# A change to a kernel

A Trainium2 kernel in raw Bass for eight cores. Each change is traced through the code before it is run; then its result is given, and at the end why.

## The inputs

From the reference program:

~~~python
kernel_name = 'mk_prb_d1_jaxref_r8_ec6bf3'
_drawn_inputs = setup_inputs
def setup_inputs(seed: int=0):
    np.random.seed(seed)
    _w = jnp.asarray
    def _L0_attn_setup():
        import jax, jax.numpy as jnp
        import numpy as np
        import math
        EMB = 128
        HEADS = 16
        B, S = (2, 256)
        key = jax.random.key(seed)
        k_x, k_wq, k_bq, k_wu, k_bu = jax.random.split(key, 5)
        lim = 1.0 / math.sqrt(EMB)
        x = jax.random.normal(k_x, (B, S, EMB), dtype=jnp.float32)
        wq = jax.random.uniform(k_wq, (EMB, EMB), jnp.float32, -lim, lim)
        bq = jax.random.uniform(k_bq, (EMB,), jnp.float32, -lim, lim)
        wu = jax.random.uniform(k_wu, (EMB, EMB), jnp.float32, -lim, lim)
        bu = jax.random.uniform(k_bu, (EMB,), jnp.float32, -lim, lim)
        return {'x': x, 'wq': wq, 'bq': bq, 'wu': wu, 'bu': bu}
    _L0_attn_in = _L0_attn_setup()
    def _L0_ffn_setup():
        import jax, jax.numpy as jnp
        import numpy as np
        D_IN, D_HID = (128, 512)
        def _ternary(key, shape):
            return jax.random.randint(key, shape, -1, 2).astype(jnp.float32)
        def _tlin(x, w, s):
            return jnp.einsum('bsi,oi->bso', x, w) * s
        key = jax.random.key(seed)
        ks = jax.random.split(key, 12)
        inv = lambda fan: 1.0 / np.sqrt(fan).astype(np.float32)
        return {'x': jax.random.normal(ks[0], (4, 256, D_IN), dtype=jnp.float32), 'w1_w': _ternary(ks[1], (D_HID, D_IN)), 'w1_s': jax.random.uniform(ks[2], (D_HID,), dtype=jnp.float32) * inv(D_IN), 'w2_w': _ternary(ks[3], (D_HID, D_IN)), 'w2_s': jax.random.uniform(ks[4], (D_HID,), dtype=jnp.float32) * inv(D_IN), 'h1_w': _ternary(ks[5], (D_HID, D_HID)), 'h1_s': jax.random.uniform(ks[6], (D_HID,), dtype=jnp.float32) * inv(D_HID), 'h2_w': _ternary(ks[7], (D_HID, D_HID)), 'h2_s': jax.random.uniform(ks[8], (D_HID,), dtype=jnp.float32) * inv(D_HID), 'w3_w': _ternary(ks[9], (D_IN, D_HID)), 'w3_s': jax.random.uniform(ks[10], (D_IN,), dtype=jnp.float32) * inv(D_HID)}
    _L0_ffn_in = _L0_ffn_setup()
    _d = {'L0_attn_x': _L0_attn_in['x'], 'L0_attn_wq': _L0_attn_in['wq'], 'L0_attn_bq': _L0_attn_in['bq'], 'L0_attn_wu': _L0_attn_in['wu'], 'L0_attn_bu': _L0_attn_in['bu'], 'L0_ffn_w1_w': _L0_ffn_in['w1_w'], 'L0_ffn_w1_s': _L0_ffn_in['w1_s'], 'L0_ffn_w2_w': _L0_ffn_in['w2_w'], 'L0_ffn_w2_s': _L0_ffn_in['w2_s'], 'L0_ffn_h1_w': _L0_ffn_in['h1_w'], 'L0_ffn_h1_s': _L0_ffn_in['h1_s'], 'L0_ffn_h2_w': _L0_ffn_in['h2_w'], 'L0_ffn_h2_s': _L0_ffn_in['h2_s'], 'L0_ffn_w3_w': _L0_ffn_in['w3_w'], 'L0_ffn_w3_s': _L0_ffn_in['w3_s']}
    _x0 = _d['L0_attn_x']
    _d['L0_attn_x'] = jax.random.normal(jax.random.fold_in(jax.random.key(seed), 1), (32, 256, 128), dtype=_x0.dtype)
    del _x0
    return _d
def setup_inputs(seed=0):
    import zlib
    import numpy as np
    out = dict(_drawn_inputs(seed))
    spreads = {}
    factors = {}
    for name, (base, spread) in spreads.items():
        noise = np.random.default_rng([zlib.crc32(name.encode()), seed]).standard_normal(out[name].shape)
        drawn = base * np.exp(spread * noise) if base else spread * noise
        out[name] = jnp.asarray(drawn.astype(out[name].dtype))
    for name, factor in factors.items():
        out[name] = (out[name] * factor).astype(out[name].dtype)
    return out
~~~

## The kernel

This version passes the check below. Parts that the changes do not touch are left out, as marked.

~~~python
from contextlib import ExitStack
import numpy as np
import concourse.bass as bass
from concourse import mybir
from concourse.alu_op_type import AluOpType as ALU
F32 = mybir.dt.float32
F32R = mybir.dt.float32r
I32 = mybir.dt.int32
I16 = mybir.dt.int16
ACT = mybir.ActivationFunctionType
AX = mybir.AxisListType
CORES = 8
BATCH, SEQ, EMB, HID = 32, 256, 128, 512
TOKENS = BATCH * SEQ // CORES
P = 128
HEADS = 16
HD = EMB // HEADS
NJ = EMB // HD
POS = SEQ
BLOCK_TOK = SEQ // NJ
EPS = 1e-5
GELU_CUBE = 0.044715
GELU_SLOPE = float(np.sqrt(2.0 / np.pi))
SCORE_SCALE = 1.0 / float(np.sqrt(EMB))
TT = 512
TILES = TOKENS // TT
SUB = TT // P
SUBS = TOKENS // P
KB = HID // P
QUAD = 32
QUADS = P // QUAD
HALVES = QUAD // BLOCK_TOK
PARTS = QUAD // HD
CHUNKS = POS // P
GROUPS = SUBS * HALVES
PAIRS = NJ // CHUNKS
PAIR = CHUNKS * HD
UP = 0
# ... lines 39 to 41 left out
WCOLS = W3 + KB * P
SECTIONS = (UP, H1), (H1, H2), (H2, W3), (W3, WCOLS)
LOADS = (UP, UP + 2 * P), (UP + 2 * P, UP + 4 * P), (UP + 4 * P, H1), (H1, H2), (H2, W3), (W3, WCOLS)
UP_LOAD = 0, 1, 2, 2
SCALES, BIAS_U = 0, 4 * KB + 1
IDENT = BIAS_U + 1
SMALL_A = IDENT + P
WQ = SMALL_A
BIAS_Q = WQ + P
WU = BIAS_Q + P
SMALL = WU + P
LARGEST_EXPONENT = 60.0
E_RING = 3
UNITS = TILES * KB
UP_SLOTS = 3
SCORE_SLOTS = 3
WARM_UPS = 12
RING = 4
STORES = (0, 2), (2, 4), (4, 6), (6, 7), (7, 8)
def fast(nc, io, mem, sem, general):
    bank = mem["bank"]
# ... lines 63 to 66 left out
    q_full, v_flat, probs = mem["q_full"], mem["v_flat"], mem["probs"]
# ... lines 68 to 75 left out
    moved_slots = xn_hi[:], xn_lo[:], mid_hi[:, :, 0], mid_hi[:, :, 1]
    def keys(s):
        return moved_slots[s % RING][:, 0].rearrange("p (h c n) -> p h c n", h=HALVES, c=CHUNKS)
    def queries(s):
        return moved_slots[s % RING][:, 1].rearrange("p (h n) -> p h n", h=HALVES)
    def up_slot(k):
        return bank[:, 2 * (k % UP_SLOTS):2 * (k % UP_SLOTS) + 2]
    def hidden_bank(n):
        return bank[:, 7] if n == 2 * UNITS - 1 else bank[:, (4 + n) % 6]
    def score_slot(i):
        first = 2 * ((i + 1) % SCORE_SLOTS)
        return bank[:, first:first + 2]
    def sub_bank(s):
        return bank[:, 6 + s % 2]
    def weighted(s, h, c, g):
        return v_aug[:, s, g * HALVES + h].rearrange("p (v b) -> p b v", b=CHUNKS)[:, c]
    def flip_area(s):
        return sub_bank(s)[:, P:2 * P]
    def project_area(s):
        if s >= SUBS - 3:
            return bank[:, s - (SUBS - 3), 0:P]
        return sub_bank(s)[:, 2 * P:3 * P]
    with nc.Block() as block:
        @block.sync
        def _(sp):
            x = io["x"].rearrange("p (u s e) -> u p s e", u=TILES, s=SUB)
            def load_raw(n):
                first, end = LOADS[n]
                sp.dma_start(raw[:, first:end], io["weights"][:, first:end]).then_inc(sem[f"raw_loaded{n}"], 16)
            def move_turned(s):
                sp.wait_ge(sem["turned"], (CHUNKS + 1) * (s + 1))
                if s < 2:
                    sp.wait_ge(sem["up_done"], UNITS)
                elif s < RING:
                    sp.wait_ge(sem["hidden_done"], 2 * UNITS)
                else:
                    sp.wait_ge(sem["scores_done"], 2 * HALVES * (s - RING + 1))
                sp.dma_start(moved_slots[s % RING].bitcast(F32), turned[:, s % 2]).then_inc(sem[f"moved{s % RING}"], 16)
            def move_values(u):
                sp.wait_ge(sem["v_spread"], CHUNKS * (u + 1))
                if u == 0:
                    sp.wait_ge(sem["gated_high_done"], UNITS - 2)
                    sp.wait_ge(sem["gated_low_done"], UNITS - 2)
                    sp.wait_ge(sem["gated_low_pool"], 2)
                for n in range(P // BLOCK_TOK):
                    sp.dma_start(v_aug[:, u * SUB:(u + 1) * SUB, n, 0:PAIR], v_flat[n * BLOCK_TOK:(n + 1) * BLOCK_TOK, u].rearrange("t m s e -> t (m s) e")
                                 ).then_inc(sem[f"v_moved{u}"], 16)
            def store(first, end):
                if end > SUBS - 2:
                    sp.wait_ge(sem["tail_added"], end - (SUBS - 2))
                else:
                    sp.wait_ge(sem["attention_added"], end)
                sp.dma_start(io["out"][:, first * P:end * P], y_sum[:, first * P:end * P]).then_inc(sem["y_stored"], 16)
            sp.dma_start(x_nat[:, 0], x[0]).then_inc(sem["x_loaded0"], 16)
            sp.dma_start(mem["small"][:, 0:SMALL_A], io["small"][:, 0:SMALL_A]).then_inc(sem["small_a_loaded"], 16)
            sp.dma_start(x_nat[:, 1], x[1]).then_inc(sem["x_loaded1"], 16)
            load_raw(0)
            load_raw(1)
            load_raw(2)
            sp.wait_ge(sem["x_loaded0"], 16)
            load_raw(3)
            sp.dma_start(mem["small"][:, SMALL_A:SMALL], io["small"][:, SMALL_A:SMALL]).then_inc(sem["small_b_loaded"], 16)
            sp.dma_start(y_sum[:], io["xT"]).then_inc(sem["xT_loaded"], 16)
            load_raw(4)
            load_raw(5)
            for s in range(TILES):
                move_turned(s)
            for u in range(TILES):
                move_values(u)
            for s in range(TILES, SUBS):
                move_turned(s)
            for first, end in STORES:
                store(first, end)
            general["sync"](sp)
        @block.gpsimd
        def _(pool):
            pool.memset(mem["minus_half"][:], -0.5).then_inc(sem["const_set"], 1)
            pool.wait_ge(sem["const_set"], 1)
            def power(u):
                pool.wait_ge(sem["var_ready"], u + 1)
                nc.gpsimd.tensor_tensor(mem["rstd"][:, u], mem["var_eps"][:, u], mem["minus_half"][:], ALU.pow).then_inc(sem["rstd_ready"], 1)
            def round_up_weights(b):
                pool.wait_ge(sem[f"raw_loaded{UP_LOAD[b]}"], 16)
                at = UP + 2 * b * P
                nc.gpsimd.tensor_copy(w_hi[:, at:at + 2 * P], raw[:, at:at + 2 * P]).then_inc(sem["up_rounded"], 1)
            def round_weights(n):
                first, end = SECTIONS[n]
                pool.wait_ge(sem[f"raw_loaded{n + 2}"], 16)
                for at in range(first, end, HID):
                    if n == 1 and at == first + 3 * HID:
                        gated_high(1)
                        gated_low(1)
                    nc.gpsimd.tensor_copy(w_hi[:, at:at + HID], raw[:, at:at + HID]).then_inc(sem["w_rounded"], 1)
            def square_norms(u):
                pool.wait_ge(sem["q_added"], u + 1)
                q = q_full[:, u].rearrange("p s e -> p (s e)")
                nc.gpsimd.tensor_tensor(q_square[:, u], q, q, ALU.mult).then_inc(sem["squared"], 1)
                heads = q_square[:, u].rearrange("p (n d) -> p n d", d=HD)
                for step, half in enumerate((HD // 2, HD // 4, HD // 8)):
                    pool.wait_ge(sem["squared"], 4 * u + step + 1)
                    to = heads[:, :, 0:half] if half > 1 else mem["norms"][:, u * SUB * NJ:(u + 1) * SUB * NJ].unsqueeze(2)
                    nc.gpsimd.tensor_tensor(to, heads[:, :, 0:half], heads[:, :, half:2 * half], ALU.add).then_inc(sem["squared"], 1)
            def q_low(u):
                pool.wait_ge(sem["q_high_done"], u + 1)
                parts = q_parts[:, u].rearrange("p s j c d -> p (s j) c d")
                nc.gpsimd.tensor_tensor(parts[:, :, 1], q_full[:, u].rearrange("p s (j d) -> p (s j) d", d=HD), parts[:, :, 0].bitcast(F32),
                                        ALU.subtract).then_inc(sem["q_low_done"], 1)
            def gated_high(k):
                pool.wait_ge(sem["gated"], k + 1)
                nc.gpsimd.tensor_copy(up_hi[:, k // KB, k % KB], hf[:, k]).then_inc(sem["gated_high_pool"], 1)
            def gated_low(k):
                pool.wait_ge(sem["gated_high_pool"], k + 1)
                high, low = up_hi[:, k // KB, k % KB], up_lo[:, k // KB, k % KB]
                nc.gpsimd.tensor_tensor(low, hf[:, k], high.bitcast(F32), ALU.subtract).then_inc(sem["gated_low_pool"], 1)
            def set_ones():
                pool.wait_ge(sem["gated_high_done"], UNITS - 2)
                pool.wait_ge(sem["gated_low_done"], UNITS - 2)
                pool.wait_ge(sem["gated_low_pool"], 2)
                pool.memset(v_aug[:, :, :, PAIR:], 1.0).then_inc(sem["ones_set"], 1)
            power(0)
            round_up_weights(0)
            power(1)
            round_up_weights(2)
            round_up_weights(3)
            gated_high(0)
            gated_low(0)
            round_weights(1)
            round_weights(2)
            q_low(0)
            square_norms(0)
            q_low(1)
            square_norms(1)
            round_weights(3)
            set_ones()
            general["gpsimd"](pool)
        @block.vector
        def _(dve):
            dve.memset(mid_lo[:, 0, 0].bitcast(F32), 0.0).then_inc(sem["zeros_set"], 1)
            dve.memset(mem["ones_row"][:], 1.0).then_inc(sem["ones_ready"], 1)
            def statistics(u):
                dve.wait_ge(sem[f"x_loaded{u}"], 16)
                for s in range(SUB):
                    nc.vector.bn_stats(out=mem["stats"][:, u, s], in_=x_nat[:, u, s]).then_inc(sem["stats_done"], 1)
            def variance(u):
                dve.wait_ge(sem["stats_done"], SUB * (u + 1))
                for s in range(SUB):
                    nc.vector.bn_aggr(out=mem["moments"][:, u, s], in_=mem["stats"][:, u, s]).then_inc(sem["moments_done"], 1)
                dve.wait_ge(sem["moments_done"], SUB * (u + 1))
                nc.vector.tensor_scalar(mem["var_eps"][:, u], mem["moments"][:, u, :, 1], EPS, None, ALU.add).then_inc(sem["var_ready"], 1)
            def centre(s):
                dve.wait_ge(sem["moments_done"], s + 1)
                nc.vector.tensor_scalar(xn_nat[:, 0, s], x_nat[:, 0, s], mem["moments"][:, 0, s, 0:1], None, ALU.subtract).then_inc(sem["centred"], 1)
            def scale(s):
                dve.wait_ge(sem["rstd_ready"], 1)
                dve.wait_ge(sem["centred"], s + 1)
                nc.vector.tensor_scalar(xn_nat[:, 0, s], xn_nat[:, 0, s], mem["rstd"][:, 0, s:s + 1], None, ALU.mult).then_inc(sem["scaled"], 1)
            def normalise(u):
                dve.wait_ge(sem["moments_done"], SUB * (u + 1))
                dve.wait_ge(sem["rstd_ready"], u + 1)
                for s in range(SUB):
                    nc.vector.tensor_scalar(xn_nat[:, u, s], x_nat[:, u, s], mem["moments"][:, u, s, 0:1], mem["rstd"][:, u, s:s + 1],
                                            ALU.subtract, ALU.mult).then_inc(sem["normed"], 1)
            def xn_low(u):
                dve.wait_ge(sem["transposed"], u + 1)
                dve.wait_ge(sem["xn_hi_done"], u + 1)
                nc.vector.tensor_tensor(xn_lo[:, u], sub_bank(u), xn_hi[:, u].bitcast(F32), ALU.subtract).then_inc(sem["xn_lo_done"], 1)
            def add_bias_q(u):
                dve.wait_ge(sem["q_product"], u + 1)
                nc.vector.tensor_tensor(q_full[:, u], sub_bank(u).rearrange("p (s e) -> p s e", s=SUB),
                                        mem["bias_q"].unsqueeze(1).broadcast_to([P, SUB, P]), ALU.add).then_inc(sem["q_added"], 1)
            def gate(k):
                u, b = divmod(k, KB)
                dve.wait_ge(sem["silu_done"], k + 1)
                nc.vector.scalar_tensor_tensor(out=hf[:, k], in0=up_slot(k)[:, 1], scalar=scales[:, KB + b:KB + b + 1],
                                               in1=silu_out[:, k % UP_SLOTS], op0=ALU.mult, op1=ALU.mult).then_inc(sem["gated"], 1)
            def gated_low(k):
                dve.wait_ge(sem["gated_high_done"], k - 1)
                high, low = up_hi[:, k // KB, k % KB], up_lo[:, k // KB, k % KB]
                nc.vector.tensor_tensor(low, hf[:, k], high.bitcast(F32), ALU.subtract).then_inc(sem["gated_low_done"], 1)
            def hidden_low(n):
                layer, k = divmod(n, UNITS)
                high, low = (h[:, k // KB, k % KB] for h in hidden_out[layer])
                if n == 2 * UNITS - 2:
                    dve.wait_ge(sem["gelu_done"], n + 1)
                    nc.vector.tensor_copy(high, hidden_bank(n)).then_inc(sem["last_high_done"], 1)
                    dve.wait_ge(sem["last_high_done"], 1)
                else:
                    dve.wait_ge(sem["high_done"], n + 1)
                nc.vector.tensor_tensor(low, hidden_bank(n), high.bitcast(F32), ALU.subtract).then_inc(sem["low_done"], 1)
# ... lines 265 to 275 left out
            def late_parts():
                half_x, inner = o_tok[:, 0], o_tok[:, 1]
                high, low = up_hi[:, TILES - 1, KB - 1], up_lo[:, TILES - 1, KB - 1]
                dve.wait_ge(sem["late_tanh"], 1)
                nc.vector.scalar_tensor_tensor(out=inner, in0=inner, scalar=1.0, in1=half_x, op0=ALU.add, op1=ALU.mult).then_inc(sem["late_steps"], 1)
                dve.wait_ge(sem["late_steps"], 5)
                nc.vector.tensor_copy(high, inner).then_inc(sem["late_steps"], 1)
                dve.wait_ge(sem["late_steps"], 6)
                nc.vector.tensor_tensor(low, inner, high.bitcast(F32), ALU.subtract).then_inc(sem["low_done"], 1)
            def judge_weights(n):
                first, end = SECTIONS[n]
                dve.wait_ge(sem[f"raw_loaded{n + 2}"], 16)
                if n == 0:
                    dve.wait_ge(sem["raw_loaded0"], 16)
                    dve.wait_ge(sem["raw_loaded1"], 16)
                low_halves = raw[:, first:end].bitcast(I16).rearrange("p (w two) -> p w two", two=2)[:, :, 0]
                nc.vector.tensor_reduce(out=mem["low_bits"][:, n:n + 1], in_=low_halves, axis=AX.X, op=ALU.max, apply_absolute_value=True
                                        ).then_inc(sem["weights_judged"], 1)
            def worst_low_bits():
                dve.wait_ge(sem["weights_judged"], len(SECTIONS))
                nc.vector.tensor_reduce(out=mem["largest"][:, 1:2], in_=mem["low_bits"][:], axis=AX.X, op=ALU.max).then_inc(sem["worst_ready"], 1)
            def largest_norms():
                dve.wait_ge(sem["squared"], 4 * TILES)
                nc.vector.tensor_reduce(out=mem["largest"][:, 0:1], in_=mem["norms"][:], axis=AX.X, op=ALU.max).then_inc(sem["largest_done"], 1)
            def peak_score():
                dve.wait_ge(sem["largest_flipped"], 1)
                nc.vector.tensor_reduce(out=mem["peak"][:, 0:1], in_=flip_area(0)[0:1], axis=AX.X, op=ALU.max).then_inc(sem["peak_done"], 1)
            def shift():
                dve.wait_ge(sem["peak_spread"], 1)
                nc.vector.tensor_scalar(mem["shift"][:], project_area(0)[:, 0:1], -SCORE_SCALE, None, ALU.mult).then_inc(sem["shift_ready"], 1)
# ... lines 306 to 315 left out
                nc.vector.tensor_scalar(mem["flag"][:], parts[:, 1:2], -1.0, None, ALU.not_equal).then_inc(sem["flag_ready"], 1)
            def turn(s):
                src = q_parts[:, s // SUB, s % SUB].bitcast(F32)
                dve.wait_ge(sem["q_low_done"], s // SUB + 1)
                if s < 2:
                    dve.wait_ge(sem["transposed"], TILES)
                else:
                    dve.wait_ge(sem[f"moved{(s - 2) % RING}"], 16 * ((s - 2) // RING + 1))
                for c in range(CHUNKS):
                    nc.vector.transpose(turned[:, s % 2, 0].rearrange("p (h c t m) -> p c m h t", h=HALVES, c=CHUNKS, m=PAIRS)[:, c],
                                        src.rearrange("p (m b) c d -> p b m (c d)", b=CHUNKS)[:, c].unsqueeze(2).broadcast_to([P, PAIRS, 2, 2 * HD])).then_inc(sem["turned"], 1)
                nc.vector.transpose(turned[:, s % 2, 1].rearrange("p (h j t) -> p j h t", h=HALVES, j=NJ),
                                    src.unsqueeze(3).broadcast_to([P, NJ, 2, 2, HD])).then_inc(sem["turned"], 1)
            def turn_outputs(s):
                dve.wait_ge(sem["pv_done"], HALVES * (s + 1))
                nc.vector.transpose(o_tok[:, s % 2], sub_bank(s)).then_inc(sem["o_turned"], 1)
                by_head = o_tok[:, s % 2].rearrange("p (j v) -> p j v", v=QUAD)
                dve.wait_ge(sem["o_turned"], s + 1)
                nc.vector.reciprocal(o_inv[:, s % 2], by_head[:, :, HD]).then_inc(sem["o_inverted"], 1)
                dve.wait_ge(sem["o_inverted"], s + 1)
                if s >= 2:
                    dve.wait_ge(sem["o_flipped"], s - 1)
                nc.vector.tensor_tensor(o_nat[:, s % 2].rearrange("p (j d) -> p j d", d=HD), by_head[:, :, 0:HD],
                                        o_inv[:, s % 2].unsqueeze(2).broadcast_to([P, NJ, HD]), ALU.mult).then_inc(sem["o_normed"], 1)
            def features_out(s):
                dve.wait_ge(sem["o_flipped"], s + 1)
                if s >= 2:
                    dve.wait_ge(sem["projected"], s - 1)
                nc.vector.tensor_copy(o_feat[:, 0, (s % 2) * P:(s % 2 + 1) * P], flip_area(s)).then_inc(sem["o_copied"], 1)
            def add_attention(s):
                dve.wait_ge(sem["projected"], s + 1)
                dve.wait_ge(sem["ff_added"], s // SUB + 1)
                to = y_sum[:, s * P:(s + 1) * P]
                nc.vector.scalar_tensor_tensor(out=to, in0=project_area(s), scalar=mem["bias_u"], in1=to, op0=ALU.add, op1=ALU.add
                                               ).then_inc(sem["attention_added"], 1)
            def add_feed_forward(u):
                dve.wait_ge(sem["down_done"], u + 1)
                dve.wait_ge(sem["xT_loaded"], 16)
                to = y_sum[:, u * TT:(u + 1) * TT]
                nc.vector.scalar_tensor_tensor(out=to, in0=sub_bank(u), scalar=scales[:, 4 * KB:4 * KB + 1], in1=to, op0=ALU.mult, op1=ALU.add
                                               ).then_inc(sem["ff_added"], 1)
# ... lines 357 to 398 left out
                    turn(2)
                if n == 13:
                    shift()
                    raise_flag()
                hidden_low(n)
            late_argument()
            add_feed_forward(0)
            late_parts()
            turn(3)
            add_feed_forward(1)
            for s in range(SUBS - 2):
                turn_outputs(s)
                if s == SUBS - 3:
                    ahead = dve.mark_branch_hint_location()
                    flag = general["flagged"](dve)
                features_out(s)
                if s + RING < SUBS:
                    turn(s + RING)
                add_attention(s)
            turn_outputs(SUBS - 2)
            turn_outputs(SUBS - 1)
            general["vector"](dve, flag, ahead)
        @block.scalar
        def _(act):
            def load_table(function):
                nc.scalar.activation(mem["table_row"][:], mem["ones_row"][0:1, 0:1], function).then_inc(sem["tables_loaded"], 1)
            def spread_values(u):
                act.wait_ge(sem["q_added"], u + 1)
                for c in range(CHUNKS):
                    nc.scalar.activation(v_flat[:, u].rearrange("p m s (d c) -> p c m s d", c=CHUNKS)[:, c], q_full[:, u].rearrange("p s (m c d) -> p c m s d", m=PAIRS, c=CHUNKS)[:, c],
                                         ACT.Identity).then_inc(sem["v_spread"], 1)
            def scale(s):
                act.wait_ge(sem["rstd_ready"], 1)
                act.wait_ge(sem["centred"], s + 1)
                nc.scalar.activation(xn_nat[:, 0, s], xn_nat[:, 0, s], ACT.Identity, scale=mem["rstd"][:, 0, s:s + 1]).then_inc(sem["scaled_act"], 1)
            def round_up_weights(b):
                act.wait_ge(sem[f"raw_loaded{UP_LOAD[b]}"], 16)
                at = UP + 2 * b * P
                nc.scalar.activation(w_hi[:, at:at + 2 * P], raw[:, at:at + 2 * P], ACT.Identity).then_inc(sem["up_rounded_act"], 1)
            def xn_high(u):
                act.wait_ge(sem["transposed"], u + 1)
                nc.scalar.activation(xn_hi[:, u], sub_bank(u), ACT.Identity).then_inc(sem["xn_hi_done"], 1)
            def xn_whole(u):
                act.wait_ge(sem["xn_lo_done"], u + 1)
                nc.scalar.activation(xn_full[:, u], sub_bank(u), ACT.Identity).then_inc(sem["xn_full_done"], 1)
            def silu(k):
                act.wait_ge(sem["up_done"], k + 1)
                if k >= UP_SLOTS:
                    act.wait_ge(sem["gated"], k - UP_SLOTS + 1)
                nc.scalar.activation(silu_out[:, k % UP_SLOTS], up_slot(k)[:, 0], ACT.Silu, scale=scales[:, k % KB:k % KB + 1]).then_inc(sem["silu_done"], 1)
            def gated_high(k):
                act.wait_ge(sem["gated"], k + 1)
                nc.scalar.activation(up_hi[:, k // KB, k % KB], hf[:, k], ACT.Identity).then_inc(sem["gated_high_done"], 1)
            def q_high(u):
                act.wait_ge(sem["q_added"], u + 1)
                nc.scalar.activation(q_parts[:, u].rearrange("p s j c d -> p (s j) c d")[:, :, 0], q_full[:, u].rearrange("p s (j d) -> p (s j) d", d=HD),
                                     ACT.Identity).then_inc(sem["q_high_done"], 1)
            def gelu(n):
                layer, k = divmod(n, UNITS)
                b = k % KB
                act.wait_ge(sem["hidden_done"], n + 1)
                nc.scalar.activation(hidden_bank(n), hidden_bank(n), ACT.Gelu, scale=scales[:, (2 + layer) * KB + b:(2 + layer) * KB + b + 1]
                                     ).then_inc(sem["gelu_done"], 1)
            def hidden_high(n):
                layer, k = divmod(n, UNITS)
                act.wait_ge(sem["gelu_done"], n + 1)
                if layer == 1:
                    act.wait_ge(sem["hidden_done"], UNITS)
                nc.scalar.activation(hidden_out[layer][0][:, k // KB, k % KB], hidden_bank(n), ACT.Identity).then_inc(sem["high_done"], 1)
            def exponents(n, half):
                act.wait_ge(sem["scores_done"], 2 * n + half + 1)
                if n == 0 and half == 0:
                    act.wait_ge(sem["shift_ready"], 1)
                if n >= E_RING and half == 0:
                    act.wait_ge(sem["pv_done"], n - E_RING + 1)
                nc.scalar.activation(probs[:, n % E_RING, half].rearrange("p g m -> p (g m)"), score_slot(2 * n + half).rearrange("p g n -> p (g n)"),
                                     ACT.Exp, bias=mem["shift"][:, 0:1], scale=SCORE_SCALE).then_inc(sem["exp_done"], 1)
            def late_tanh():
                act.wait_ge(sem["late_steps"], 4)
                nc.scalar.activation(o_tok[:, 1], o_tok[:, 1], ACT.Tanh, scale=2 * GELU_SLOPE).then_inc(sem["late_tanh"], 1)
            def last_features(s):
                act.wait_ge(sem["o_flipped"], s + 1)
                act.wait_ge(sem["projected"], s - 1)
                nc.scalar.activation(o_feat[:, 0, (s % 2) * P:(s % 2 + 1) * P], flip_area(s), ACT.Identity).then_inc(sem["tail_copied"], 1)
            def last_sums(s):
                act.wait_ge(sem["projected"], s + 1)
                nc.scalar.activation(y_sum[:, s * P:(s + 1) * P], project_area(s), ACT.Identity, bias=mem["bias_u"]).then_inc(sem["tail_added"], 1)
            def last_blocks():
                for s in (SUBS - 2, SUBS - 1):
                    last_features(s)
                    last_sums(s)
            act.wait_ge(sem["ones_ready"], 1)
            load_table(ACT.Silu)
            for s in range(SUB // 2, SUB):
                scale(s)
            xn_high(0)
            round_up_weights(1)
            for k in range(UNITS):
                silu(k)
                if k == 1:
                    xn_high(1)
                if KB <= k < 2 + KB:
                    gated_high(k - 2)
# ... lines 502 to 510 left out
                if n == 0:
                    xn_whole(1)
                if n == 3:
                    q_high(0)
                if n == 4:
                    q_high(1)
                if n == 5:
                    spread_values(0)
                if n == 6:
                    spread_values(1)
            act.wait_ge(sem["tables_loaded"], 2)
            load_table(ACT.Exp)
            for n in range(GROUPS):
                for half in range(2):
                    exponents(n, half)
                if n == 1:
                    late_tanh()
            general["scalar"](act, last_blocks)
        @block.tensor
        def _(pe):
            def warm_up(times, to):
                for _ in range(times):
                    nc.tensor.matmul(to, zeros[:, 0:P], zeros, start=True, stop=True)
            def flip_inputs(u):
                for s in range(SUB) if u else (0, 2, 1, 3):
                    if u:
                        pe.wait_ge(sem["normed"], s + 1)
                    elif s < SUB // 2:
                        pe.wait_ge(sem["scaled"], s + 1)
                    else:
                        pe.wait_ge(sem["scaled_act"], s - SUB // 2 + 1)
                    last = nc.tensor.transpose(sub_bank(u)[:, s * P:(s + 1) * P], xn_nat[:, u, s], mem["ident"])
                last.then_inc(sem["transposed"], 1)
            def q_product(u):
                if u == 0:
                    pe.wait_ge(sem["small_b_loaded"], 16)
                pe.wait_ge(sem["xn_full_done"], u + 1)
                pe.wait_ge(sem["xn_hi_done"], u + 1)
                pe.wait_ge(sem["xn_lo_done"], u + 1)
                for s in range(SUB):
                    last = nc.tensor.matmul(sub_bank(u)[:, s * P:(s + 1) * P], xn_full[:, u, s * P:(s + 1) * P], mem["wq"], start=True, stop=True)
                last.then_inc(sem["q_product"], 1)
            def up(k):
                u, b = divmod(k, KB)
# ... lines 555 to 562 left out
                for n, a in enumerate((xn_hi, xn_lo)):
                    if b == 0 and n == 1:
                        pe.wait_ge(sem["xn_lo_done"], u + 1)
                    for half in range(2):
                        at = UP + (2 * b + half) * P
                        last = nc.tensor.matmul(up_slot(k)[:, half], w_hi[:, at:at + P], a[:, u], start=(n == 0), stop=(n == 1))
                last.then_inc(sem["up_done"], 1)
            def hidden(n):
                layer, k = divmod(n, UNITS)
# ... lines 572 to 580 left out
                for i in range(KB):
# ... lines 582 to 590 left out
                    for part, h in enumerate((high, low)):
                        last = nc.tensor.matmul(hidden_bank(n), w_hi[:, at + i * HID:at + i * HID + P], h[:, u, i], start=(i == 0 and part == 0),
                                                stop=(i == KB - 1 and part == 1))
                last.then_inc(sem["hidden_done"], 1)
            def down(u):
                if u == 0:
                    pe.wait_ge(sem["w_rounded"], 2 * KB + 1)
                    pe.wait_ge(sem["shift_ready"], 1)
                else:
                    pe.wait_ge(sem["late_steps"], 1)
                for i in range(KB):
                    pe.wait_ge(sem["low_done"], UNITS + u * KB + i + 1)
                    for part, h in enumerate((up_hi, up_lo)):
                        last = nc.tensor.matmul(sub_bank(u), w_hi[:, W3 + i * P:W3 + (i + 1) * P], h[:, u, i], start=(i == 0 and part == 0),
                                                stop=(i == KB - 1 and part == 1))
                last.then_inc(sem["down_done"], 1)
            def flip_largest():
                pe.wait_ge(sem["largest_done"], 1)
                pe.wait_ge(sem["q_added"], 1)
                nc.tensor.transpose(flip_area(0)[0:1], mem["largest"][:, 0:1], mem["ident"]).then_inc(sem["largest_flipped"], 1)
            def spread_peak():
                pe.wait_ge(sem["peak_done"], 1)
                pe.wait_ge(sem["ones_ready"], 1)
                nc.tensor.matmul(project_area(0)[:, 0:1], mem["ones_row"][:], mem["peak"][:, 0:1], start=True, stop=True).then_inc(sem["peak_spread"], 1)
            def flip_worst():
                pe.wait_ge(sem["worst_ready"], 1)
                pe.wait_ge(sem["q_added"], 2)
                nc.tensor.transpose(flip_area(1)[0:1], mem["largest"][:, 1:2], mem["ident"]).then_inc(sem["worst_flipped"], 1)
            def scores(n, halves):
                s, h = divmod(n, HALVES)
                if h == 0:
                    pe.wait_ge(sem[f"moved{s % RING}"], 16 * (s // RING + 1))
                last = {}
                for c in range(CHUNKS):
                    for g in range(2 * halves[0], 2 * halves[-1] + 2):
                        rows = slice(g * QUAD, (g + 1) * QUAD)
                        to = score_slot(2 * n + g // 2)[:, g % 2, c * POS:(c + 1) * POS]
                        last = nc.tensor.matmul(to, keys(s)[rows, h, c], queries(s)[rows, h], start=True, stop=True)
                        if c == CHUNKS - 1 and g % 2 == 1:
                            last.then_inc(sem["scores_done"], 1)
            def weighted_values(n):
                s, h = divmod(n, HALVES)
                pe.wait_ge(sem["exp_done"], 2 * n + 2)
                if h == 0:
                    pe.wait_ge(sem[f"v_moved{s // SUB}"], 16 * (P // BLOCK_TOK))
                    if s == 0:
                        pe.wait_ge(sem["ones_set"], 1)
                    if s < 2:
                        pe.wait_ge(sem["ff_added"], s + 1)
                    elif s == SUBS - 1:
                        pe.wait_ge(sem["o_copied"], s - 1)
                    else:
                        pe.wait_ge(sem["attention_added"], s - 1)
                for c in range(CHUNKS):
                    for g in range(QUADS):
                        rows = slice(g * QUAD, (g + 1) * QUAD)
                        out = sub_bank(s)[rows].rearrange("p (j t) -> p j t", j=NJ)[:, :, h * BLOCK_TOK:(h + 1) * BLOCK_TOK]
                        last = nc.tensor.matmul(out, weighted(s, h, c, g), probs[:, n % E_RING, g // 2, g % 2, c * POS:(c + 1) * POS],
                                                start=(c == 0), stop=(c == CHUNKS - 1))
                last.then_inc(sem["pv_done"], 1)
            def flip_outputs(s):
                pe.wait_ge(sem["o_normed"], s + 1)
                nc.tensor.transpose(flip_area(s), o_nat[:, s % 2], mem["ident"]).then_inc(sem["o_flipped"], 1)
            def project(s):
                pe.wait_ge(sem["o_copied"], s + 1)
                if s == SUBS - 3:
                    pe.wait_ge(sem["exp_done"], 2 * GROUPS - 2)
                nc.tensor.matmul(project_area(s), mem["wu"], o_feat[:, 0, (s % 2) * P:(s % 2 + 1) * P], start=True, stop=True).then_inc(sem["projected"], 1)
            def old_sums(s):
                pe.wait_ge(sem["exp_done"], 2 * GROUPS)
                pe.wait_ge(sem["ff_added"], TILES)
                nc.tensor.matmul(project_area(s), mem["ident"], y_sum[:, s * P:(s + 1) * P], start=True, stop=False)
            def project_onto_sums(s):
                pe.wait_ge(sem["tail_copied"], s - (SUBS - 2) + 1)
                nc.tensor.matmul(project_area(s), mem["wu"], o_feat[:, 0, (s % 2) * P:(s % 2 + 1) * P], start=False, stop=True).then_inc(sem["projected"], 1)
            def last_blocks():
                project_onto_sums(SUBS - 2)
                flip_outputs(SUBS - 1)
                project_onto_sums(SUBS - 1)
            pe.wait_ge(sem["zeros_set"], 1)
            warm_up(WARM_UPS, bank[:, 3])
            pe.wait_ge(sem["small_a_loaded"], 16)
            flip_inputs(0)
            warm_up(2, bank[:, 3])
            for k in range(UNITS):
                up(k)
                if k == 1:
                    flip_inputs(1)
            for n in range(2 * UNITS - 1):
# ... lines 680 to 684 left out
                if n == 10:
                    flip_largest()
                if n == 12:
                    spread_peak()
                    flip_worst()
            pe.wait_ge(sem["low_done"], 14)
            scores(0, (0, 1))
            hidden(2 * UNITS - 1)
            pe.wait_ge(sem["low_done"], 15)
            pe.wait_ge(sem["exp_done"], 1)
            scores(1, (0, 1))
            down(0)
            for n in range(2, GROUPS):
                s, h = divmod(n, HALVES)
                if n == GROUPS - 2:
                    ahead = pe.mark_branch_hint_location()
                pe.wait_ge(sem["exp_done"], 2 * n - 1)
                scores(n, (0, 1))
                weighted_values(n - 2)
                if h == 0 and s >= 2:
                    flip_outputs(s - 2)
                if n == HALVES + 1:
                    down(1)
                if h == 1 and 2 <= s < SUBS - 1:
                    project(s - 2)
            project(SUBS - 3)
            weighted_values(GROUPS - 2)
            weighted_values(GROUPS - 1)
            flag = general["flagged"](pe)
            flip_outputs(SUBS - 2)
            old_sums(SUBS - 2)
            old_sums(SUBS - 1)
            general["tensor"](pe, flag, ahead, last_blocks)
def general_programs(nc, io, mem, sem):
    ring, pair, misc = mem["bank"][:, 0:4], mem["bank"][:, 4:6], mem["bank"][:, 6:8]
    xn, scales, y_sum = mem["xn_full"], mem["scales"], mem["y_sum"]
    raw = mem["raw"]
    hidden_a = mem["hf"][:].rearrange("p (u b) t -> p u b t", u=TILES)
    hidden_b = mem["probs"][:, 0:TILES].rearrange("p u i j t -> p u (i j) t")
    gate_out = mem["probs"][:, E_RING - 1, 0, 0]
    heads, values = mem["rows"][:, 0, 0].rearrange("p s e -> p (s e)").rearrange("p (h n) -> p h n", h=HALVES), mem["values"][:]
    row_probs, key_probs = (mem["probs"][:, 0, 0, half].rearrange("p (c k) -> p c k", c=CHUNKS) for half in range(2))
    o_tok, o_inv, o_nat, o_feat = mem["o_tok"][:, 0], mem["o_inv"][:, 0], mem["o_nat"][:, 0], mem["o_feat"][:, 0, 0:P]
# ... lines 728 to 731 left out
    def s_(name):
        return sem["general_" + name]
    def flagged(engine):
        engine.wait_ge(sem["flag_ready"], 1)
        return engine.value_load(mem["flag"][0:1, 0:1])
    def sync(sp):
        flag = flagged(sp)
        sp.wait_ge(sem["y_stored"], 16 * len(STORES))
        with sp.If(flag != 0):
            sp.dma_start(y_sum[:], io["xT"]).then_inc(s_("xT_loaded"), 16)
            sp.wait_ge(s_("attention_added"), SUBS)
            sp.dma_start(io["out"], y_sum[:]).then_inc(s_("stored"), 16)
            sp.wait_ge(s_("stored"), 16)
    def gpsimd(pool):
        flag = flagged(pool)
        pool.wait_ge(sem["pv_done"], GROUPS)
        with pool.If(flag != 0):
            pool.memset(values, 1.0).then_inc(s_("ones_set"), 1)
    def tensor(pe, flag, ahead, last_blocks):
        def up(k, u, b):
            if k >= 1:
                pe.wait_ge(s_("gated"), k)
            for half in range(2):
                at = UP + (2 * b + half) * P
                last = nc.tensor.matmul(ring[:, half], raw[:, at:at + P], xn[:, u], start=True, stop=True)
            last.then_inc(s_("up_done"), 1)
        def hidden(n, layer, u, b):
            if n == 0:
                pe.wait_ge(s_("gated"), len(units))
            else:
                pe.wait_ge(s_("gelu_done"), n)
            h, at = ((hidden_a, H1), (hidden_b, H2))[layer]
            for i in range(KB):
                last = nc.tensor.matmul(ring[:, 0], raw[:, at + i * HID + b * P:at + i * HID + (b + 1) * P], h[:, u, i],
                                        start=(i == 0), stop=(i == KB - 1))
            last.then_inc(s_("hidden_done"), 1)
        def down(u):
            pe.wait_ge(s_("gelu_done"), len(hidden_layers))
            for i in range(KB):
                last = nc.tensor.matmul(pair[:, u], raw[:, W3 + i * P:W3 + (i + 1) * P], hidden_a[:, u, i], start=(i == 0), stop=(i == KB - 1))
            last.then_inc(s_("down_done"), 1)
        def one_block(n, s, h, g):
            rows = slice(g * QUAD, g * QUAD + HD)
# ... lines 775 to 778 left out
            for c in range(CHUNKS):
                last = nc.tensor.matmul(ring[:, 2, c * HD:(c + 1) * HD], heads[rows, h, c * P:(c + 1) * P], mem["ident"][rows, rows], start=True, stop=True)
            last.then_inc(s_("v_done"), 1)
            if n >= 1:
                pe.wait_ge(s_("exp_done"), CHUNKS * n)
            for c in range(CHUNKS):
                last = nc.tensor.matmul(ring[:, 0, c * POS:(c + 1) * POS], heads[rows, h, c * P:(c + 1) * P], heads[rows, h], start=True, stop=True)
            last.then_inc(s_("scores_done"), 1)
            pe.wait_ge(s_("exp_done"), CHUNKS * (n + 1))
            if n >= 1:
                pe.wait_ge(s_("probs_out"), n)
            for key in range(CHUNKS):
                for c in range(CHUNKS):
                    at = key * POS + c * P
                    last = nc.tensor.transpose(ring[:, 1, at:at + P], row_probs[:, c, key * P:(key + 1) * P], mem["ident"])
            last.then_inc(s_("flipped"), 1)
            pe.wait_ge(s_("probs_out"), n + 1)
            pe.wait_ge(s_("v_out"), n + 1)
# ... lines 797 to 802 left out
        def project(s):
            pe.wait_ge(s_("o_normed"), s + 1)
            if s >= 1:
                pe.wait_ge(s_("o_copied"), s)
            nc.tensor.transpose(misc[:, 1, 0:P], o_nat, mem["ident"]).then_inc(s_("o_flipped"), 1)
            pe.wait_ge(s_("o_copied"), s + 1)
            if s >= 1:
                pe.wait_ge(s_("attention_added"), s)
            nc.tensor.matmul(ring[:, 3, 0:P], mem["wu"], o_feat, start=True, stop=True).then_inc(s_("projected"), 1)
        pe.br_eq(flag, 0, on_true="tensor_last", on_false="tensor_general").branch_hint(ahead)
# ... lines 813 to 830 left out
        flag = flagged(act)
        act.br_eq(flag, 0, on_true="scalar_last", on_false="scalar_general")
# ... lines 833 to 854 left out
        def gate(k, u, b):
            dve.wait_ge(s_("silu_done"), k + 1)
            nc.vector.scalar_tensor_tensor(out=hidden_a[:, u, b], in0=ring[:, 1], scalar=scales[:, KB + b:KB + b + 1], in1=gate_out,
                                           op0=ALU.mult, op1=ALU.mult).then_inc(s_("gated"), 1)
        def add_feed_forward(u):
            dve.wait_ge(s_("down_done"), u + 1)
            dve.wait_ge(s_("xT_loaded"), 16)
            to = y_sum[:, u * TT:(u + 1) * TT]
            nc.vector.scalar_tensor_tensor(out=to, in0=pair[:, u], scalar=scales[:, 4 * KB:4 * KB + 1], in1=to, op0=ALU.mult, op1=ALU.add
                                           ).then_inc(s_("ff_added"), 1)
        def turn_heads(s):
            if s >= 1:
                dve.wait_ge(s_("pv_done"), per_sub * s)
            src = mem["q_full"][:, s // SUB, s % SUB].rearrange("p (j d) -> p j d", d=HD).unsqueeze(2).broadcast_to([P, NJ, PARTS, HD])
            nc.vector.transpose(heads.rearrange("p h (j t) -> p j h t", j=NJ), src).then_inc(s_("heads_turned"), 1)
# ... lines 870 to 893 left out
            nc.vector.tensor_copy(o_feat, misc[:, 1, 0:P]).then_inc(s_("o_copied"), 1)
# ... lines 895 to 899 left out
        dve.br_eq(flag, 0, on_true="vector_end", on_false="vector_general").branch_hint(ahead)
# ... lines 901 to 913 left out
SEMS = ("x_loaded0 x_loaded1 small_a_loaded small_b_loaded raw_loaded0 raw_loaded1 raw_loaded2 raw_loaded3 raw_loaded4 raw_loaded5 xT_loaded y_stored zeros_set tables_loaded const_set "
# ... lines 915 to 919 left out
GENERAL_SEMS = [f"general_{n}" for n in (
    "xT_loaded stored up_done silu_done gated hidden_done gelu_done down_done ff_added heads_turned v_done v_out ones_set scores_done "
    "max_done shift_ready exp_done flipped probs_out pv_done o_turned o_inverted o_normed o_flipped o_copied projected attention_added").split()]
INPUTS = ("x", "xT", "weights", "small")
def build(nc, arrays):
    io = {n: nc.dram_tensor(f"in_{n}", arrays[f"in_{n}"].shape, F32, kind="ExternalInput").ap() for n in INPUTS}
    io["out"] = nc.dram_tensor("out_T", (EMB, TOKENS), F32, kind="ExternalOutput").ap()
    with ExitStack() as keep:
        mem = {}
        def sbuf(stack, name, shape, dtype=F32):
            mem[name] = stack.enter_context(nc.sbuf_tensor(name, shape, dtype))
        def psum(stack, name, shape):
            mem[name] = stack.enter_context(nc.psum_tensor(name, shape, F32))
# ... lines 933 to 937 left out
        for name, first, end in (("scales", SCALES, BIAS_U), ("bias_u", BIAS_U, IDENT), ("ident", IDENT, SMALL_A), ("wq", WQ, BIAS_Q),
                                 ("bias_q", BIAS_Q, WU), ("wu", WU, SMALL)):
            mem[name] = mem["small"][:, first:end]
        sem = {n: keep.enter_context(nc.semaphore(n)) for n in SEMS + GENERAL_SEMS}
# ... lines 942 to 956 left out
def kernel(L0_attn_x, L0_attn_wq, L0_attn_bq, L0_attn_wu, L0_attn_bu, L0_ffn_w1_w, L0_ffn_w1_s, L0_ffn_w2_w, L0_ffn_w2_s,
# ... lines 958 to 960 left out
    def laid(a):
        return np.ascontiguousarray(np.asarray(a))
    def inputs_down(w):
        return np.asarray(w).T.reshape(-1, P, w.shape[0]).transpose(1, 0, 2).reshape(P, -1)
    def columns(v):
        return np.asarray(v).reshape(-1, P).T
# ... lines 967 to 969 left out
    small += [np.eye(P, dtype=np.float32), np.asarray(L0_attn_wq).T, np.tile(np.asarray(L0_attn_bq), (P, 1)), np.asarray(L0_attn_wu).T]
# ... lines 971 to 978 left out
~~~

## The check

Each version is built for the chip and then run in the instruction-level simulator with its race detector on. The run must end, and the outputs must be finite and agree with the reference within bounds. A version can fail by a data race, a semaphore race, a deadlock, NaN or inf, wrong values, a read of memory that it has not written, or a refusal by the build. The simulator fills memory that was never written with NaN and refuses most reads of bytes that still belong to an earlier tile.

## Change 1, to the kernel above

~~~diff
--- before.py
+++ after.py
@@ -128,8 +128,8 @@
                 sp.dma_start(io["out"][:, first * P:end * P], y_sum[:, first * P:end * P]).then_inc(sem["y_stored"], 16)
             sp.dma_start(x_nat[:, 0], x[0]).then_inc(sem["x_loaded0"], 16)
             sp.dma_start(mem["small"][:, 0:SMALL_A], io["small"][:, 0:SMALL_A]).then_inc(sem["small_a_loaded"], 16)
+            load_raw(0)
             sp.dma_start(x_nat[:, 1], x[1]).then_inc(sem["x_loaded1"], 16)
-            load_raw(0)
             load_raw(1)
             load_raw(2)
             sp.wait_ge(sem["x_loaded0"], 16)
@@ -408,14 +408,15 @@
             add_feed_forward(1)
             for s in range(SUBS - 2):
                 turn_outputs(s)
-                if s == SUBS - 3:
-                    ahead = dve.mark_branch_hint_location()
-                    flag = general["flagged"](dve)
                 features_out(s)
                 if s + RING < SUBS:
                     turn(s + RING)
+                if s == SUBS - 3:
+                    turn_outputs(SUBS - 2)
                 add_attention(s)
-            turn_outputs(SUBS - 2)
+            ahead = dve.mark_branch_hint_location()
+            flag = general["flagged"](dve)
+            features_out(SUBS - 2)
             turn_outputs(SUBS - 1)
             general["vector"](dve, flag, ahead)
         @block.scalar
@@ -476,6 +477,13 @@
             def late_tanh():
                 act.wait_ge(sem["late_steps"], 4)
                 nc.scalar.activation(o_tok[:, 1], o_tok[:, 1], ACT.Tanh, scale=2 * GELU_SLOPE).then_inc(sem["late_tanh"], 1)
+            def last_exponents(c):
+                n, first = GROUPS - 1, 2 * ((2 * GROUPS - 1) % SCORE_SLOTS)
+                act.wait_ge(sem["scores_done"], 2 * n + c + 1)
+                if c == 0:
+                    act.wait_ge(sem["pv_done"], n - E_RING + 1)
+                nc.scalar.activation(probs[:, n % E_RING].rearrange("p h g m -> p (h g) m")[:, :, c * POS:(c + 1) * POS], bank[:, first:first + QUADS, c * POS:(c + 1) * POS],
+                                     ACT.Exp, bias=mem["shift"][:, 0:1], scale=SCORE_SCALE).then_inc(sem["exp_done"], 1)
             def last_features(s):
                 act.wait_ge(sem["o_flipped"], s + 1)
                 act.wait_ge(sem["projected"], s - 1)
@@ -484,9 +492,9 @@
                 act.wait_ge(sem["projected"], s + 1)
                 nc.scalar.activation(y_sum[:, s * P:(s + 1) * P], project_area(s), ACT.Identity, bias=mem["bias_u"]).then_inc(sem["tail_added"], 1)
             def last_blocks():
-                for s in (SUBS - 2, SUBS - 1):
-                    last_features(s)
-                    last_sums(s)
+                last_sums(SUBS - 2)
+                last_features(SUBS - 1)
+                last_sums(SUBS - 1)
             act.wait_ge(sem["ones_ready"], 1)
             load_table(ACT.Silu)
             for s in range(SUB // 2, SUB):
@@ -520,11 +528,13 @@
                     spread_values(1)
             act.wait_ge(sem["tables_loaded"], 2)
             load_table(ACT.Exp)
-            for n in range(GROUPS):
+            for n in range(GROUPS - 1):
                 for half in range(2):
                     exponents(n, half)
                 if n == 1:
                     late_tanh()
+            for c in range(CHUNKS):
+                last_exponents(c)
             general["scalar"](act, last_blocks)
         @block.tensor
         def _(pe):
@@ -648,6 +658,23 @@
                         last = nc.tensor.matmul(out, weighted(s, h, c, g), probs[:, n % E_RING, g // 2, g % 2, c * POS:(c + 1) * POS],
                                                 start=(c == 0), stop=(c == CHUNKS - 1))
                 last.then_inc(sem["pv_done"], 1)
+            def last_scores():
+                for c in range(CHUNKS):
+                    for g in range(QUADS):
+                        rows = slice(g * QUAD, (g + 1) * QUAD)
+                        to = score_slot(2 * GROUPS - 2 + g // 2)[:, g % 2, c * POS:(c + 1) * POS]
+                        last = nc.tensor.matmul(to, keys(SUBS - 1)[rows, HALVES - 1, c], queries(SUBS - 1)[rows, HALVES - 1], start=True, stop=True)
+                    last.then_inc(sem["scores_done"], 1)
+            def last_values(c):
+                s, h = SUBS - 1, HALVES - 1
+                pe.wait_ge(sem["exp_done"], 2 * GROUPS - 1 + c)
+                for g in range(QUADS):
+                    rows = slice(g * QUAD, (g + 1) * QUAD)
+                    out = sub_bank(s)[rows].rearrange("p (j t) -> p j t", j=NJ)[:, :, h * BLOCK_TOK:(h + 1) * BLOCK_TOK]
+                    last = nc.tensor.matmul(out, weighted(s, h, c, g), probs[:, (GROUPS - 1) % E_RING, g // 2, g % 2, c * POS:(c + 1) * POS],
+                                            start=(c == 0), stop=(c == CHUNKS - 1))
+                if c == CHUNKS - 1:
+                    last.then_inc(sem["pv_done"], 1)
             def flip_outputs(s):
                 pe.wait_ge(sem["o_normed"], s + 1)
                 nc.tensor.transpose(flip_area(s), o_nat[:, s % 2], mem["ident"]).then_inc(sem["o_flipped"], 1)
@@ -657,14 +684,16 @@
                     pe.wait_ge(sem["exp_done"], 2 * GROUPS - 2)
                 nc.tensor.matmul(project_area(s), mem["wu"], o_feat[:, 0, (s % 2) * P:(s % 2 + 1) * P], start=True, stop=True).then_inc(sem["projected"], 1)
             def old_sums(s):
-                pe.wait_ge(sem["exp_done"], 2 * GROUPS)
+                pe.wait_ge(sem["exp_done"], 2 * GROUPS - 2 if s == SUBS - 2 else 2 * GROUPS - 1)
                 pe.wait_ge(sem["ff_added"], TILES)
                 nc.tensor.matmul(project_area(s), mem["ident"], y_sum[:, s * P:(s + 1) * P], start=True, stop=False)
             def project_onto_sums(s):
-                pe.wait_ge(sem["tail_copied"], s - (SUBS - 2) + 1)
+                if s == SUBS - 1:
+                    pe.wait_ge(sem["tail_copied"], 1)
+                else:
+                    pe.wait_ge(sem["o_copied"], s + 1)
                 nc.tensor.matmul(project_area(s), mem["wu"], o_feat[:, 0, (s % 2) * P:(s % 2 + 1) * P], start=False, stop=True).then_inc(sem["projected"], 1)
             def last_blocks():
-                project_onto_sums(SUBS - 2)
                 flip_outputs(SUBS - 1)
                 project_onto_sums(SUBS - 1)
             pe.wait_ge(sem["zeros_set"], 1)
@@ -694,7 +723,7 @@
             pe.wait_ge(sem["exp_done"], 1)
             scores(1, (0, 1))
             down(0)
-            for n in range(2, GROUPS):
+            for n in range(2, GROUPS - 1):
                 s, h = divmod(n, HALVES)
                 if n == GROUPS - 2:
                     ahead = pe.mark_branch_hint_location()
@@ -707,12 +736,17 @@
                     down(1)
                 if h == 1 and 2 <= s < SUBS - 1:
                     project(s - 2)
+            weighted_values(GROUPS - 3)
+            pe.wait_ge(sem["exp_done"], 2 * GROUPS - 3)
+            last_scores()
             project(SUBS - 3)
             weighted_values(GROUPS - 2)
-            weighted_values(GROUPS - 1)
+            flip_outputs(SUBS - 2)
+            last_values(0)
+            old_sums(SUBS - 2)
             flag = general["flagged"](pe)
-            flip_outputs(SUBS - 2)
-            old_sums(SUBS - 2)
+            last_values(1)
+            project_onto_sums(SUBS - 2)
             old_sums(SUBS - 1)
             general["tensor"](pe, flag, ahead, last_blocks)
 def general_programs(nc, io, mem, sem):
~~~

### Trace

1. The hunks in order.
 - sync: `load_raw(0)` moves ahead of the `x_nat[:, 1]` load.
 - vector: for s = 5, `turn_outputs(6)` runs before `add_attention(5)`. The flag load follows the loop, and `features_out(6)` is new on this engine.
 - scalar: `last_exponents(c)` replaces both halves of group 15. It touches `probs[:, 0]`, four banks and `exp_done`. `last_blocks` drops `last_features(6)`.
 - tensor: `last_scores`, `last_values(c)`, new waits in `old_sums` and `project_onto_sums`, loop end at 14, and a new tail order.

2. Constants: SUBS 8, HALVES 2, GROUPS 16, CHUNKS 2, POS 256, E_RING 3, SCORE_SLOTS 3, QUADS 4.

3. Load order. Does anything wait by position on the queue? `raw_loaded0` and `x_loaded1` are separate semaphores, each reaching 16 from its own DMA. The destinations are disjoint, so the swap changes only time.

4. Bank numbers of group 15. `score_slot(30)` starts at 2·(31 % 3) = 2 and `score_slot(31)` at 2·(32 % 3) = 4. `last_exponents` computes 2·(31 % 3) = 2 and reads `bank[:, 2:6]`. Both views are [128, 4, 256] per c, and the (h g) order of `probs` matches. ScalarE may read PSUM and write SBUF. The operands agree.

5. Do the new scores overwrite live ones? Banks 2-3 last held index 27 (group 13, half 1), and banks 4-5 held index 28 (group 14, half 0). The wait `2 * GROUPS - 3` = 29 covers exponents 0 to 28. Index 29 sits in banks 0-1, which `last_scores` does not write. Keys come from `moved3`, whose wait ran in `scores(14)`. The old contents are retired.

6. Ring slot 15 % 3 = 0 of `probs` was last read by `weighted_values(12)`. `last_exponents(0)` waits `pv_done` ≥ 13, which is that group. Closed.

7. What lies between `last_exponents(0)` and the second chunk of `last_scores`? The tensor queue issues c = 0, g 0..3, into columns 0:256 of banks 2, 3, 4, 5, and the last increments `scores_done` to 31. It then issues c = 1, g 0..3, into columns 256:512 of the same four banks, reaching 32. The scalar engine waits `2 * n + c + 1` = 31 for c = 0, then reads columns 0:256 of banks 2 to 5. No wait orders that read against the c = 1 matmuls, neither before nor after them.

8. Are the bytes shared? No: the columns are disjoint. The bank is shared, and each matmul writes all 128 partitions, so every quadrant is shared too. The Trainium skill's PSUM page says that a TensorE write and a ScalarE read of one bank and quadrant at the same time raise a collision even at disjoint columns, with wrong data for the reader; the guard must be by bank.

9. Did the old code have this overlap? In `scores(n)`, increments come only at `c == CHUNKS - 1 and g % 2 == 1`. After the first, banks of half 0 are complete, and the remaining matmul writes half 1's banks. Each exponent read a finished pair. Likewise `xn_whole` waits `xn_lo_done`, though both instructions only read `sub_bank(u)`; that wait serves bank exclusion alone. The new split by column loses this property.

10. Could time hide it? `last_scores` starts once `exp_done` is 29, while `exponents(14, 1)` may still run over 1024 elements per partition. The c = 1 matmuls would probably finish first. That is duration, not a semaphore edge. A detector working on ordering sees an unordered pair; one working on bytes or actual overlap may not.

11. `last_exponents(1)` waits 32, after all the score matmuls, so it reads complete data. `last_values(0)` waits `exp_done` 31 and reads the c = 0 columns of `probs` while the scalar engine writes c = 1 columns. This is SBUF with disjoint bytes, so no clash arises.

12. Accumulation in `last_values`: c = 0 starts and c = 1 adds, per quadrant of bank 7. Between them only `old_sums(6)` issues, into bank 1, so no first matmul clears bank 7. `weighted_values(14)` precedes and its half is finished, with its data untouched by bit clearing.

13. `old_sums(7)` waits only 31 and writes bank 2. Does `last_exponents(1)` still read bank 2? The preceding `last_values(1)` waits 32 on the same queue, so that read is over. `old_sums(6)` writes bank 1 after exponents 28 and 29 (wait 30).

14. Progress in the tail. `turn_outputs(6)` needs `pv_done` 14, supplied by `weighted_values(13)` before `last_scores`. `project(5)` needs `o_copied` 6, from `features_out(5)`. `flip_outputs(6)` needs `o_normed` 7, then `features_out(6)` needs `o_flipped` 7 and raises `o_copied` to 7. `project_onto_sums(6)` takes that. No circle appears.

15. Tail buffers. `features_out(6)` writes `o_feat` slot 0 after `projected` 5, meaning `project(4)` has read it. `last_features(7)` waits `projected` 6, so slot 1 is free; `tail_copied` becomes 1 and `project_onto_sums(7)` expects 1. `last_sums(6)` and `(7)` wait 7 and 8. `add_attention(5)` reads bank 0, which no later tail matmul on the ordinary path writes. The general branches are partly left out, and nothing is concluded from them.

16. Weighing: counts, slots and values close. The one open access is `last_exponents(0)` on banks 2 to 5 beside the c = 1 matmuls of `last_scores`. The forecast is a PSUM bank conflict reported as a data race. The doubt is whether the detector judges by bank and order, or by bytes and time.

Verdict before the run: it fails with a data race (chance of passing: 35 in 100).

### Result

The version failed with a data race.

~~~text
PsumBankConflict: PSUM bank conflict (core 0): Activation READ(bank) and the earlier PE WRITE(bank) both use PSUM bank 2, partitions 0-31, and nothing orders them: the earlier instruction is PE instruction #457 and engine Activation is only synchronized with PE instructions through #456.
Prior Instruction I-2343 :  PE Matmult out=[dt.float32@bank_set+1280:[[4096, 128], [1, 256]]] in=[dt.float32r@mid_hi_set+2816:[[4096, 32], [1, 256]], dt.float32r@mid_hi_set+896:[[4096, 32], [1, 128]]] start_tensor_calc=True stop_tensor_calc=True tile_size=(32, 128) tile_position=(0, 0) 
Current Instruction I-1406 : ACT Activation wait:S[pv_done]>=13 out=[dt.float32@probs_set:[[6144, 128], [512, 4], [1, 256]]] in=[dt.float32@bank_set+1024:[[4096, 128], [512, 4], [1, 256]], dt.float32@shift_set:[[1, 128], [1, 1]], 0.08838834764831843, 0] func=ActivationFunctionType.Exp  update:S[exp_done]++1
~~~

## Trying a fix

Steps 7 and 8 found this fault. The Activation read I-1406 is `last_exponents(0)`, ordered only through PE #456. PE #457, I-2343, is the first c = 1 score matmul, into bank 2. Waiting for all 32 score counts supplies the missing order.

~~~diff
--- before.py
+++ after.py
@@ -480,5 +480,5 @@
             def last_exponents(c):
                 n, first = GROUPS - 1, 2 * ((2 * GROUPS - 1) % SCORE_SLOTS)
-                act.wait_ge(sem["scores_done"], 2 * n + c + 1)
+                act.wait_ge(sem["scores_done"], 2 * n + CHUNKS)
                 if c == 0:
                     act.wait_ge(sem["pv_done"], n - E_RING + 1)
~~~

Both exponents of group 15 now follow every matmul of `last_scores`, so banks 2 to 5 have no writer beside them. The score matmuls need only `exp_done` 29, hence no circle. `last_values(0)` still needs only count 31, and the tensor writes beside the second exponent go to banks 0, 1, 6 and 7. The remaining risk is a hidden fault in the reordered tail or in a left-out part. Chance of passing: 88 in 100.

The patched version passed the check.

The run confirms that waiting for all eight score matmuls closes the fault in the simulator, and the check reports no second one; it was not run on a chip. This cures the fault. It gives up the overlap of `last_exponents(0)` with the c = 1 score matmuls, while the early `last_values(0)` stays. No printed wait asks for the count 31 of `scores_done` any more, but that increment is still needed for the count to reach 32. No other printed place needs the same mend.

## Why change 1 failed

The deciding rule is the one on the Trainium skill's PSUM page: guard by bank and quadrant, not by address. Before the change, an increment of `scores_done` came only when both banks of a half were finished, so a reader never met a later matmul in its own banks. A chip would be harmed whenever the accesses overlap: the page records an error status and wrong data for the reader.

The trace in hindsight. Steps 7 and 8 decided it. Step 9 has a small slip: "the remaining matmul writes half 1's banks". After the increment at c = 1, g = 1, two matmuls remain, g = 2 and g = 3; its conclusion stands. Step 10 left open whether the detector judges by order or by bytes and time. The result settles this: it reports the unordered pair by bank, though the bytes differ. The timing remark in step 10 was a guess and was not measured. The pass of the patched version agrees, in the simulator, with the places that steps 5, 6 and 11 to 15 closed.

To carry over. When a PSUM producer and its reader are re-split by columns instead of banks, check that every matmul into each bank and quadrant the reader touches is ordered either before the read or after it, not just the matmuls into the columns it needs.
